# A change to a kernel

A Trainium2 kernel in raw Bass. Each change is traced through the code before it is run; then its result is given, and at the end why.

## The inputs

From the reference program:

~~~python
kernel_name = 'mk_gnn_resnorm_d2_gnn_r64_1c672e'
~~~

The reference program's inputs, by name, type and shape:

~~~text
x: float32 [50000, 128]
src: int32 [12500]
dst: int32 [12500]
L0_gnn_W1: float32 [128, 256]
L0_gnn_b1: float32 [256]
L0_gnn_W2: float32 [256, 128]
L0_gnn_b2: float32 [128]
L1_gnn_weight: float32 [4, 128, 128]
L1_gnn_w_ih: float32 [384, 128]
L1_gnn_w_hh: float32 [384, 128]
L1_gnn_b_ih: float32 [384]
L1_gnn_b_hh: float32 [384]
~~~

## The kernel

This version passes the check below. Parts that the changes do not touch are left out, as marked.

~~~python
import concourse.bass as bass
from concourse import mybir
from contextlib import ExitStack
def gcn_resnorm_ggnn_resnorm(
    nc: bass.Bass,
    x: bass.AP, src: bass.AP, dst: bass.AP,
    W1: bass.AP, b1: bass.AP, W2: bass.AP, b2: bass.AP,
    gw: bass.AP, w_ih: bass.AP, w_hh: bass.AP, b_ih: bass.AP, b_hh: bass.AP,
    out: bass.AP,
):
    f32 = mybir.dt.float32
    bf16 = mybir.dt.bfloat16
# ... lines 13 to 21 left out
    JD = 8
    DW = P * JD
    D = -(-N // DW)
# ... lines 25 to 41 left out
    def node_rows(t, e):
        return t[base(e):base(e) + DW, :].rearrange("(p j) f -> p j f", j=JD)
    def blocks_c(i):
        return min(JC, NT - i * JC)
# ... lines 46 to 63 left out
    def hop2(d, part):
        i, at = divmod(d - H2 - part, 2)
        return i if at == 0 and 0 <= i < NC else None
# ... lines 67 to 70 left out
    with ctx:
# ... lines 72 to 85 left out
        W12 = sb("W12", [P, P])
# ... lines 87 to 143 left out
        xT = sb("xT", [P, DW])
        xr = [sb(f"xr{i}", [P, JD, P]) for i in range(2)]
        z1 = sb("z1", [P, JD, P])
        xn = sb("xn", [P, JD, P])
        xf = sb("xf", [P, JD, P])
        vO = [sb(f"vO{i}", [P, JD, P]) for i in range(2)]
        stg = [sb(f"stg{i}", [P, JD, P]) for i in range(2)]
# ... lines 151 to 165 left out
        class Norm:
            def __init__(self, tag):
                self.st = sb("st" + tag, [P, JD, 6])
                self.ag = sb("ag" + tag, [P, JD, 2])
                self.rs = sb("rs" + tag, [P, JD])
                self.nm = sb("nm" + tag, [P, JD])
                self.stats = sem("stats_ready_" + tag)
                self.aggr = sem("aggr_ready_" + tag)
                self.rstd = sem("rstd_ready_" + tag)
                self.nmr = sem("nmr_ready_" + tag)
        ln1, ln2, lnG = Norm("1"), Norm("2"), Norm("G")
# ... lines 177 to 185 left out
        MU = bank("pM")
# ... lines 187 to 215 left out
        gated_ready = sem("gated_ready")
# ... lines 217 to 219 left out
        xT_ready = sem("xT_ready")
        zmm_filled = sem("zmm_filled")
# ... lines 222 to 224 left out
        xn_ready = sem("xn_ready")
        st_xn = sem("st_xn")
        x1_filled = sem("x1_filled")
        x1_ready = sem("x1_ready")
        t_filled = [sem(f"t{k}_filled") for k in range(1, 5)]
        e_ready = [sem(f"e{k}_ready") for k in range(1, 4)]
        st_stg = [sem("st_stg0"), sem("st_stg1")]
        ld_xf = sem("ld_xf")
        v_ready = sem("v_ready")
# ... lines 234 to 301 left out
        def _(sp):
# ... lines 303 to 306 left out
            def store_rows(d, k):
                e, n = (d if k == 1 else d - 1), stage(d, k)
                sp.wait_ge(e_ready[k - 1], e + 1)
# ... lines 310 to 313 left out
            def store_xn(e):
                sp.wait_ge(xn_ready, e + 1)
                sp.dma_start(node_rows(tx[0], e), xn[:, :, :]).then_inc(st_xn, 16)
            def store_out(e):
# ... lines 318 to 320 left out
                sp.dma_start(node_rows(out, e), vO[e % 2][:, :, :]).then_inc(st_out[e % 2], 16)
# ... lines 322 to 351 left out
            for d in range(D + 2):
                if 1 <= d <= D:
                    if d >= 2:
                        sp.wait_ge(v_ready, d - 1)
# ... lines 356 to 360 left out
                if i is not None:
                    sp.wait_ge(zD_ready, i + 1)
                    sp.dma_start(edge_rows(tz, NS, i * JC, blocks_c(i)), zD[:, 0:blocks_c(i), :]).then_inc(st_zD, 16)
                i = hop2(d, 0)
                if i is not None:
# ... lines 366 to 368 left out
                    sp.dma_start(zDr[:, 0:blocks_c(i), :], edge_rows(tz, NS, i * JC, blocks_c(i))).then_inc(ld_zD, 16)
# ... lines 370 to 372 left out
                    sp.dma_start(xdr[:, 0:blocks_c(i), :], edge_rows(xd_d, 0, i * JC, blocks_c(i))).then_inc(ld_xd, 16)
# ... lines 374 to 380 left out
                if i is not None:
                    sp.wait_ge(g_xd, 16 * (min(i * JC + JC, NT)))
                    sp.dma_start(edge_rows(xd_d, 0, i * JC, blocks_c(i)), xdA[i % 2][:, 0:blocks_c(i), :]).then_inc(st_xd[i % 2], 16)
                i = hop1(d)
                if i is not None:
                    sp.wait_ge(zs_ready, i + 1)
                    sp.dma_start(edge_rows(tz, 0, i * JC, blocks_c(i)), zs[:, 0:blocks_c(i), :]).then_inc(st_zs, 16)
# ... lines 388 to 391 left out
                i = hop2(d, 2)
                if i is not None:
                    sp.wait_ge(xn0_ready, i + 1)
                    sp.dma_start(edge_rows(tx[0], N, i * JC, blocks_c(i)), xn0[:, 0:blocks_c(i), :]).then_inc(st_xn0, 16)
# ... lines 396 to 416 left out
        def _(pool):
# ... lines 418 to 422 left out
            def rstd(ln, n, count, normed, before):
                pool.wait_ge(ln.aggr, n + 1)
# ... lines 425 to 449 left out
            def first_source(i):
                t, n = i * JC, blocks_c(i)
# ... lines 452 to 454 left out
                gather(recS, rec[:, :], srcI, t, n, s_recg, t)
                pool.wait_ge(m_filled, max(i - 1, 0))
                gather(xsA[i % 2], x[:, :], srcI, t, n, g_xs)
            def first_own(i):
                t, n = i * JC, blocks_c(i)
                pool.wait_ge(st_xd[i % 2], 16 * (i // 2))
                gather(xdA[i % 2], x[:, :], dstI, t, n, g_xd)
                pool.wait_ge(s_recg, 16 * (t + n))
                pool.wait_ge(g_xs, 16 * (t + n))
                nc.gpsimd.tensor_tensor(xsA[i % 2][:, 0:n, :], xsA[i % 2][:, 0:n, :],
                                        recS[:, t:t + n, 1].unsqueeze(2).broadcast_to([P, n, P]), ALU.mult).then_inc(ms_ready, 1)
                pool.wait_ge(g_xd, 16 * (t + n))
                pool.wait_ge(xddT_filled, max(i - 1, 0))
                nc.gpsimd.tensor_tensor(xddA[i % 2][:, 0:n, :], xdA[i % 2][:, 0:n, :],
                                        dinvD[:, t:t + n].unsqueeze(2).broadcast_to([P, n, P]), ALU.mult).then_inc(xdd_ready, 1)
            def second_rows(i):
                if i == 0:
                    pool.wait_ge(s_idx, 2)
                    pool.wait_ge(st_zs, 16 * NC)
                    pool.wait_ge(st_zD, 16 * NC)
                pool.wait_ge(m2_filled, i)
                gather(xs, tz[:, :], idxZ, i * JC, blocks_c(i), g_xs)
            def second_scaled(i):
                t, n = i * JC, blocks_c(i)
                pool.wait_ge(g_xs, 16 * (NT + t + n))
                nc.gpsimd.tensor_tensor(xs[:, 0:n, :], xs[:, 0:n, :],
                                        recS[:, t:t + n, 1].unsqueeze(2).broadcast_to([P, n, P]), ALU.mult).then_inc(ms_ready, 1)
            def kept(d, s):
                if d < SHARED or d >= D and s % 2 == 0 or d > D:
                    return
                n = step_no(d, s)
                h = x1T if s == 0 else hT[(d - s % 2) % 2]
                pool.wait_ge(z_ready, n + 1)
                pool.wait_ge(h_ready, n)
                nc.gpsimd.tensor_tensor(dS[:, :], zS[s % 2][:, :], h[:, :], ALU.mult).then_inc(zh_ready, 1)
            pool.wait_ge(s_const, 2)
            rstd(ln1, 0, JD, xn_ready, 0)
            pool.wait_ge(s_cols, 1)
# ... lines 493 to 505 stand in the diff
                if d == 4:
                    rec_scatter(3 * d + 1)
                i = hop1(d + 2)
                if i is not None:
                    first_source(i)
                i = hop2(d + 1, 0)
# ... lines 512 to 517 stand in the diff
                    rec_scatter(3 * d + 3)
                i = hop1(d + 2)
                if i is not None:
                    first_own(i)
# ... lines 522 to 528 stand in the diff
                    for a in range(2):
                        pool.wait_ge(st_out[a], 16 * ((D + 1 - a) // 2))
                for j in range(blocks_e(g)):
                    t = g * JE + j
                    nc.gpsimd.indirect_dma_start(
                        out=out[:, :], out_offset=bass.IndirectOffsetOnAxis(ap=scatI[:, t:t + 1], axis=0),
                        in_=group_rows(g)[:, j, :], in_offset=None, bounds_check=N - 1,
                        oob_is_err=False).then_inc(s_scat, 16)
            for l in range(LEVELS):
                if l == 0:
                    pool.wait_ge(m2_filled, NC)
                    pool.wait_ge(u2_ready, NC)
                    pool.wait_ge(st_xn, 16 * D)
                    pool.wait_ge(st_xn0, 16 * NC)
                else:
                    for a in range(2):
                        pool.wait_ge(st_stg[a], 16 * ((STAGED + 1 - a) // 2))
                        pool.wait_ge(st_edge[a], 16 * ((l * NG + 1 - a) // 2))
                for g in range(NG):
                    q = l * NG + g
                    if q >= 4:
                        pool.wait_ge(me_filled, q - 3)
                    gather(xsE[q % 4], tx[l][:, :], idxX, g * JE, blocks_e(g), g_edge[q % 4])
                    if l == LEVELS - 1 and g >= 11:
                        scatter(g - 11)
            for g in range(NG - 11, NG):
                scatter(g)
        @block.tensor
        def _(pe):
            def turn(to, rows, count, signal):
                for j in range(count):
                    ins = nc.tensor.transpose(to[:, j * P:(j + 1) * P], rows[:, j, :], ident[:, :])
                ins.then_inc(signal, 1)
            def back(to, cols, count, signal):
                for j in range(count):
                    ins = nc.tensor.transpose(to[:, j * P:(j + 1) * P], cols[:, j * P:(j + 1) * P], ident[:, :])
                ins.then_inc(signal, 1)
            def rows_by(to, left, right, count, signal):
                for j in range(count):
                    ins = nc.tensor.matmul(to[:, j * P:(j + 1) * P], left[:, j * P:(j + 1) * P], right[:, :],
                                           start=True, stop=True)
                ins.then_inc(signal, 1)
# ... lines 571 to 595 left out
            turn(MU, xr[0], JD, xt_filled)
            pe.wait_ge(s_wready, 1)
            pe.wait_ge(xT_ready, 1)
            rows_by(MU, xT, W12, JD, zmm_filled)
# ... lines 600 to 603 left out
            turn(MU, xr[1], JD, xt_filled)
# ... lines 605 to 610 left out
            pe.wait_ge(xn_ready, 1)
            pe.wait_ge(xT_ready, 2)
            turn(MU, xn, JD, x1_filled)
            def between(d, s):
                i = hop1(d)
                if s == 1 and i is not None:
# ... lines 617 to 619 left out
                    turn(MG, xsA[i % 2], blocks_c(i), m_filled)
                i = hop2(d, 0)
                if s == 1 and i is not None:
# ... lines 623 to 625 left out
                    elif i == 1:
# ... lines 627 to 629 left out
                    turn(MG, xs, blocks_c(i), m2_filled)
                i = hop2(d, 3)
                if s == 1 and i is not None:
                    pe.wait_ge(xn0_ready, i + 1)
                    if i + 1 < NC:
                        pe.wait_ge(g_ready, i + 2)
                    else:
                        pe.wait_ge(hE_ready, i)
                    turn(MG, xn0, blocks_c(i), xnT_filled)
            def after(d, s):
                i = hop1(d)
                if i is not None:
                    n = blocks_c(i)
                    if s == 1:
                        pe.wait_ge(mT_ready, i + 1)
                        rows_by(MG, mT, W12, n, zs_filled)
                    if s == 2:
                        pe.wait_ge(xdd_ready, i + 1)
                        pe.wait_ge(zs_ready, i + 1)
                        turn(MG, xddA[i % 2], n, xddT_filled)
                    if s == 3:
                        pe.wait_ge(self_ready, i + 1)
                        rows_by(MG, mT, W12, n, zD_filled)
                i = hop2(d, 0)
                if s == 2 and i is not None:
                    pe.wait_ge(agg_ready, NC + i + 1)
                    back(MG, agg[(NC + i) % 2], blocks_c(i), aggT_filled)
            def reset(d, s, h):
                n = step_no(d, s)
                if n:
                    pe.wait_ge(t_ready, n)
                    if (d, s) in ((0, 2), (1, 0), (D, 1), (D, 3)):
                        pe.wait_ge(z_ready, n)
                gate(U[s % 2], 0, h, r_filled)
            def new(d, s, h):
                n = step_no(d, s)
                if n:
                    pe.wait_ge(z_ready, n)
                gate(U[1 - s % 2], 2, h, n_filled)
            def update(d, s, h):
                pe.wait_ge(r_ready, step_no(d, s) + 1)
                gate(U[s % 2], 1, h, z_filled)
            for d in range(D + 2):
# ... lines 673 to 680 stand in the diff
                if d < D:
                    update(d, 0, x1T)
                    after(d, 0)
                if d >= 2:
# ... lines 685 to 691 stand in the diff
                    h = hT[(d - 1) % 2]
                    pe.wait_ge(h_ready, done(d - 1, 1))
                    reset(d, 1, h)
                    between(d, 1)
                    new(d, 1, h)
                    if d >= 2:
                        pe.wait_ge(v_ready, d - 1)
                    else:
                        pe.wait_ge(zadd_ready, d + 2)
                    back(MU, h, JD, t_filled[1])
                    update(d, 1, h)
                    after(d, 1)
                if d < D:
                    h = hT[d % 2]
                    pe.wait_ge(h_ready, done(d, 0))
                    reset(d, 2, h)
                    if d:
                        pe.wait_ge(e_ready[1], d)
                    else:
                        pe.wait_ge(zadd_ready, d + 2)
                    if d + 2 < D:
                        pe.wait_ge(ld_xr[d % 2], 16 * (d // 2 + 2))
                        turn(MU, xr[d % 2], JD, xt_filled)
                    new(d, 2, h)
                    update(d, 2, h)
                    if d + 2 < D:
                        pe.wait_ge(xT_ready, d + 3)
                    back(MU, h, JD, t_filled[0])
                    after(d, 2)
                if 1 <= d <= D:
# ... lines 722 to 748 stand in the diff
                if q >= 2:
                    pe.wait_ge(scan_ready, q - 1)
                else:
                    pe.wait_ge(hE_ready, NC)
                turn(MG[:, a * 512:(a + 1) * 512], xsE[q % 4], blocks_e(g), me_filled)
            def rows_of(q):
                g, a = q % NG, q % 2
                pe.wait_ge(h_ready, DENSE + q + 1)
                pe.wait_ge(t_ready, DENSE + q + 1)
                back(U[1][:, a * 512:(a + 1) * 512], hE[:, g * GS:g * GS + blocks_e(g) * P], blocks_e(g), te_filled)
            for l in range(LEVELS):
                sums(l * NG)
                for g in range(NG):
                    q, w = l * NG + g, blocks_e(g) * P
                    a = q % 2
                    h, m = hE[:, g * GS:g * GS + w], aggE[a][:, 0:w]
                    side = slice(a * 512, a * 512 + w)
                    pe.wait_ge(scan_ready, q + 1)
                    if q >= 2:
                        pe.wait_ge(z_ready, DENSE + q - 1)
                    else:
                        pe.wait_ge(t_ready, DENSE)
                    nc.tensor.matmul(U[0][:, side], whT[:, 0:P], h, start=True, stop=False)
                    nc.tensor.matmul(U[0][:, side], wlT[:, l, 0:P], m, start=False, stop=True).then_inc(r_filled, 1)
                    if q < 2:
                        pe.wait_ge(z_ready, DENSE)
                    elif q - 2 < (LEVELS - 1) * NG:
                        pe.wait_ge(ee_ready, q - 1)
                    else:
                        pe.wait_ge(vE_ready, q - 1 - (LEVELS - 1) * NG)
                    nc.tensor.matmul(U[1][:, side], whT[:, 2 * P:3 * P], h, start=True, stop=True).then_inc(n_filled, 1)
                    if q >= 2:
                        pe.wait_ge(in_ready, q - 1)
                    else:
                        pe.wait_ge(v_ready, D)
                    nc.tensor.matmul(MU[:, side], wlT[:, l, 2 * P:3 * P], m, start=True, stop=True).then_inc(in_filled, 1)
                    pe.wait_ge(r_ready, DENSE + q + 1)
                    nc.tensor.matmul(U[0][:, side], whT[:, P:2 * P], h, start=True, stop=False)
                    nc.tensor.matmul(U[0][:, side], wlT[:, l, P:2 * P], m, start=False, stop=True).then_inc(z_filled, 1)
                    if g == 0:
                        sums(q + 1)
                    else:
                        rows_of(q - 1)
                    if g + 2 < NG:
                        sums(q + 2)
                rows_of(l * NG + NG - 1)
        @block.scalar
        def _(act):
            def sigmoid(to, of, bias):
                return nc.scalar.activation(to, of, ACT.Sigmoid, bias=bias)
            def reset(d, s):
                n = step_no(d, s)
                act.wait_ge(r_filled, n + 1)
                before = n - (1 if (d, s) in ((0, 2), (1, 0), (D, 1), (D, 3)) else 2)
                if before >= 0:
                    act.wait_ge(h_ready, before + 1)
                sigmoid(rS[s % 2][:, :], U[s % 2][:, :], brz[:, 0:1]).then_inc(r_ready, 1)
            def tanh(d, s):
                act.wait_ge(t_ready, step_no(d, s) + 1)
                nc.scalar.activation(rS[s % 2][:, :], rS[s % 2][:, :], ACT.Tanh, bias=b3[:, 0, 2:3]).then_inc(tanh_ready, 1)
# ... lines 809 to 814 stand in the diff
                if e:
                    act.wait_ge(zmm_filled, e)
                nc.scalar.activation(xT[:, :], MU[:, :], ACT.Identity).then_inc(xT_ready, 1)
            def sig(e):
                act.wait_ge(zadd_ready, e + 1)
                nc.scalar.activation(z1[:, :, :], z1[:, :, :], ACT.Sigmoid).then_inc(sig_ready, 1)
            def norm1(e, part):
                if part == 0:
                    act.wait_ge(ln1.nmr, e + 1)
                    if e:
                        act.wait_ge(st_xn, 16 * e)
                        act.wait_ge(x1_filled, e)
                for j in range(part * 4, part * 4 + 4):
                    ins = nc.scalar.activation(xn[:, j, :], z1[:, j, :], ACT.Identity,
                                               scale=ln1.rs[:, j:j + 1], bias=ln1.nm[:, j:j + 1])
                if part == 1:
                    ins.then_inc(xn_ready, 1)
            def x1(e):
                act.wait_ge(x1_filled, e + 1)
                if e:
                    act.wait_ge(h_ready, done(e - 1, 0))
                nc.scalar.activation(x1T[:, :], MU[:, :], ACT.Identity).then_inc(x1_ready, 1)
            def staged(d, k):
                e, n = (d if k == 1 else d - 1), stage(d, k)
                act.wait_ge(t_filled[k - 1], e + 1)
                if n >= 2:
                    act.wait_ge(st_stg[n % 2], 16 * (n // 2))
                nc.scalar.activation(flat(stg[n % 2][:, :, :]), MU[:, :], ACT.Identity).then_inc(e_ready[k - 1], 1)
            def norm2(e, part):
                if part == 0:
                    act.wait_ge(ln2.nmr, e + 1)
                v = vO[e % 2]
                for j in range(part * 4, part * 4 + 4):
                    ins = nc.scalar.activation(v[:, j, :], v[:, j, :], ACT.Identity,
                                               scale=ln2.rs[:, j:j + 1], bias=ln2.nm[:, j:j + 1])
                if part == 1:
                    ins.then_inc(o_ready, 1)
            def norm_g(i, part):
                n = blocks_c(i)
                if part == 0:
                    act.wait_ge(lnG.nmr, i + 1)
                    if i:
                        act.wait_ge(st_xn0, 16 * i)
                        act.wait_ge(xnT_filled, i)
                for j in range(part * n // 2, (part + 1) * n // 2):
                    ins = nc.scalar.activation(xn0[:, j, :], z0[:, j, :], ACT.Identity,
                                               scale=lnG.rs[:, j:j + 1], bias=lnG.nm[:, j:j + 1])
                if part == 1:
                    ins.then_inc(xn0_ready, 1)
            turned(0)
            sig(0)
            turned(1)
            norm1(0, 0)
            norm1(0, 1)
            x1(0)
# ... lines 870 to 882 stand in the diff
                if i is not None:
                    act.wait_ge(m_filled, i + 1)
                    if i:
                        act.wait_ge(zD_filled, i)
                    w = blocks_c(i) * P
                    nc.scalar.activation(mT[:, 0:w], MG[:, 0:w], ACT.Identity).then_inc(mT_ready, 1)
                i = hop2(d, 3)
                if i is not None:
                    act.wait_ge(xnT_filled, i + 1)
                    if i == 0:
                        for a in range(2):
# ... lines 894 to 902 stand in the diff
                    update(d, 1)
                i = hop2(d, 1)
                if i is not None:
# ... lines 906 to 939 stand in the diff
                act.wait_ge(te_filled, q + 1)
                if q >= 2:
                    act.wait_ge(st_edge[a], 16 * (q // 2))
                else:
                    act.wait_ge(st_stg[0], 16 * ((STAGED + 1) // 2))
                nc.scalar.activation(flat(stE[a][:, 0:blocks_e(g), :]), U[1][:, a * 512:a * 512 + w],
                                     ACT.Identity).then_inc(ee_ready, 1)
            def deviations(k):
                act.wait_ge(epsE_ready, k + 1)
                if k:
                    act.wait_ge(rsE_ready, k)
                n = batch_blocks(k)
                nc.scalar.activation(sdE[:, 0:n], agE[:, 0:n, 1], ACT.Sqrt).then_inc(sdE_ready, 1)
            def last_norm(g):
                k, j0 = batch_of(g)
                act.wait_ge(nmE_ready, k + 1)
                v = group_rows(g)
                for j in range(blocks_e(g)):
                    ins = nc.scalar.activation(v[:, j, :], v[:, j, :], ACT.Identity,
                                               scale=rsE[k % 2][:, j0 + j:j0 + j + 1], bias=nmE[k % 2][:, j0 + j:j0 + j + 1])
                ins.then_inc(oE_ready, 1)
            for l in range(LEVELS):
                for g in range(NG):
                    q, w = l * NG + g, blocks_e(g) * P
                    a = q % 2
                    act.wait_ge(r_filled, DENSE + q + 1)
                    act.wait_ge(h_ready, DENSE + max(q - 1, 0))
                    sigmoid(rE[a][:, 0:w], U[0][:, a * 512:a * 512 + w], brz[:, 0:1]).then_inc(r_ready, 1)
                    act.wait_ge(in_ready, q + 1)
                    nc.scalar.activation(rE[a][:, 0:w], rE[a][:, 0:w], ACT.Tanh, bias=b3[:, 0, 2:3]).then_inc(tanh_ready, 1)
                    act.wait_ge(z_filled, DENSE + q + 1)
                    if q >= 2:
                        act.wait_ge(gated_ready, DENSE + q - 1)
                    sigmoid(zE[a][:, 0:w], U[0][:, a * 512:a * 512 + w], brz[:, 1:2]).then_inc(z_ready, 1)
                    if l < LEVELS - 1:
                        if g:
                            out_of(q - 1)
                        continue
# ... lines 978 to 990 left out
        def _(dve):
# ... lines 992 to 1016 left out
            V.tensor_copy(W12[:, :], MG[:, 0:P])
# ... lines 1018 to 1022 left out
            def stats(ln, n, rows, j0, j1, total):
                for j in range(j0, j1):
                    ins = V.bn_stats(ln.st[:, j, :], rows[:, j, :])
                if j1 == total:
                    ins.then_inc(ln.stats, 1)
            def aggr(ln, n, count):
                dve.wait_ge(ln.stats, n + 1)
                if n:
                    dve.wait_ge(ln.nmr, n)
                for j in range(count):
                    ins = V.bn_aggr(ln.ag[:, j, :], ln.st[:, j, :])
                ins.then_inc(ln.aggr, 1)
            def zadd(e):
                dve.wait_ge(zmm_filled, e + 1)
                if e:
                    dve.wait_ge(xn_ready, e)
                V.tensor_tensor(z1[:, :, :], MU[:, :].rearrange("p (j f) -> p j f", j=JD),
                                cb2_bc[:, :].unsqueeze(1).broadcast_to([P, JD, P]), ALU.add).then_inc(zadd_ready, 1)
            def u(e):
                dve.wait_ge(sig_ready, e + 1)
                V.tensor_tensor(z1[:, :, :], z1[:, :, :], xr[e % 2][:, :, :], ALU.add).then_inc(u_ready, 1)
            def stats1(e):
                dve.wait_ge(u_ready, e + 1)
                stats(ln1, e, z1, 0, JD, JD)
# ... lines 1047 to 1052 left out
            def new_state(e, k, between=None):
# ... lines 1054 to 1056 left out
                h, to, new, z = x1T if k == 0 else hT[e % 2], hT[e % 2], rS[s % 2], zS[s % 2]
                dve.wait_ge(tanh_ready, n + 1)
                if d >= SHARED:
                    dve.wait_ge(z_ready, n + 1)
                    V.scalar_tensor_tensor(out=new[:, :], in0=z[:, :], scalar=1.0, in1=new[:, :],
                                           op0=ALU.subtract, op1=ALU.mult).then_inc(gated_ready, 1)
                    if between is not None:
                        between()
                    dve.wait_ge(gated_ready, n + 1)
                    dve.wait_ge(zh_ready, shared_no(n))
                else:
                    if n:
                        dve.wait_ge(h_ready, n)
                    V.tensor_tensor(dS[:, :], h[:, :], new[:, :], ALU.subtract).then_inc(diff_ready, 1)
                    if between is not None:
# ... lines 1072 to 1074 left out
                    V.tensor_tensor(dS[:, :], dS[:, :], z[:, :], ALU.mult).then_inc(gated_ready, 1)
                    dve.wait_ge(gated_ready, n + 1)
                if k:
                    dve.wait_ge(t_filled[k - 1], e + 1)
                elif e >= 2:
                    dve.wait_ge(t_filled[3], e - 1)
                V.tensor_tensor(to[:, :], dS[:, :], new[:, :], ALU.subtract if d >= SHARED else ALU.add).then_inc(h_ready, 1)
            def residual(e):
# ... lines 1083 to 1086 left out
                V.scalar_tensor_tensor(out=flat(vO[e % 2][:, :, :]), in0=flat(xf[:, :, :]), scalar=2.0, in1=MU[:, :],
                                       op0=ALU.mult, op1=ALU.add).then_inc(v_ready, 1)
# ... lines 1089 to 1130 left out
            def segment(i, number, of, first):
                w, to = blocks_c(i) * P, agg[number % 2]
# ... lines 1133 to 1140 left out
            def zs_rows(i):
                n = blocks_c(i)
# ... lines 1143 to 1147 left out
            def own(i):
                w = blocks_c(i) * P
# ... lines 1150 to 1153 left out
            def zD_rows(i):
# ... lines 1155 to 1157 left out
                for j in range(blocks_c(i)):
# ... lines 1159 to 1162 left out
            def second_sum(i):
                dve.wait_ge(m2_filled, i + 1)
                if i >= 2:
                    dve.wait_ge(aggT_filled, i - 1)
                elif i == 0:
                    dve.wait_ge(self_ready, NC)
                segment(i, NC + i, MG, i * JC * P)
            def second_self(i):
                dve.wait_ge(aggT_filled, i + 1)
                dve.wait_ge(ld_zD, 16 * (i + 1))
                if i:
                    dve.wait_ge(xn0_ready, i)
                else:
                    dve.wait_ge(st_zD, 16 * NC)
                for j in range(blocks_c(i)):
                    t = i * JC + j
                    ins = V.scalar_tensor_tensor(out=z0[:, j, :], in0=zDr[:, j, :], scalar=dinvD[:, t:t + 1],
                                                 in1=MG[:, j * P:(j + 1) * P], op0=ALU.mult, op1=ALU.add)
                ins.then_inc(g_ready, 1)
            def second_bias(i):
                dve.wait_ge(g_ready, i + 1)
                for j in range(blocks_c(i)):
                    t = i * JC + j
                    ins = V.scalar_tensor_tensor(out=z0[:, j, :], in0=z0[:, j, :], scalar=dinvD[:, t:t + 1],
                                                 in1=b2_bc[:, :], op0=ALU.mult, op1=ALU.add)
                ins.then_inc(gb_ready, 1)
            def second_add(i):
                n = blocks_c(i)
                dve.wait_ge(sig2_ready, i + 1)
                dve.wait_ge(ld_xd, 16 * (i + 1))
                V.tensor_tensor(z0[:, 0:n, :], z0[:, 0:n, :], xdr[:, 0:n, :], ALU.add).then_inc(u2_ready, 1)
            def second_stats(i):
                dve.wait_ge(u2_ready, i + 1)
                stats(lnG, i, z0, 0, blocks_c(i), blocks_c(i))
            edges_runs()
            zadd(0)
            edges_carried()
            u(0)
            stats1(0)
            aggr(ln1, 0, JD)
# ... lines 1203 to 1214 stand in the diff
                if d < D:
                    new_state(d, 0, (lambda: residual(d - 2)) if d >= 2 else None)
# ... lines 1217 to 1236 stand in the diff
                if d < D:
                    gates_in(d, 2)
                i = hop1(d)
                if i is not None:
                    zs_rows(i)
# ... lines 1242 to 1257 stand in the diff
                if i is not None:
                    own(i)
# ... lines 1260 to 1269 stand in the diff
                g, a, w = q % NG, q % 2, blocks_e(q % NG) * P
                dve.wait_ge(me_filled, q + 1)
                if q >= 2:
                    dve.wait_ge(z_filled, DENSE + q - 1)
                else:
                    dve.wait_ge(aggT_filled, NC)
                if q:
                    dve.wait_ge(scan_ready, q)
                start = 0.0 if g == 0 else aggE[1 - a][:, GS - 1:GS]
                V.tensor_tensor_scan(aggE[a][:, 0:w], contB[:, g * GS:g * GS + w], MG[:, a * 512:a * 512 + w], start,
                                     ALU.mult, ALU.add).then_inc(scan_ready, 1)
            def last_rows(g):
                q, w = (LEVELS - 1) * NG + g, blocks_e(g) * P
                dve.wait_ge(te_filled, q + 1)
                dve.wait_ge(ld_xnE[g % 2], 16 * (g // 2 + 1))
                V.scalar_tensor_tensor(out=hE[:, g * GS:g * GS + w], in0=flat(xnE[g % 2][:, 0:blocks_e(g), :]),
                                       scalar=2.0, in1=U[1][:, q % 2 * 512:q % 2 * 512 + w],
                                       op0=ALU.mult, op1=ALU.add).then_inc(vE_ready, 1)
            def last_stats(g):
                (k, j0), v = batch_of(g), group_rows(g)
                dve.wait_ge(vE_ready, g + 1)
                for j in range(blocks_e(g)):
                    ins = V.bn_stats(stE_[:, j0 + j, :], v[:, j, :])
                if g != BE[k][-1]:
                    return
                ins.then_inc(statsE_ready, 1)
                dve.wait_ge(statsE_ready, k + 1)
                if k:
                    dve.wait_ge(sdE_ready, k)
                n = batch_blocks(k)
                for j in range(n):
                    ins = V.bn_aggr(agE[:, j, :], stE_[:, j, :])
                ins.then_inc(varE_ready, 1)
                dve.wait_ge(varE_ready, k + 1)
                V.tensor_scalar(agE[:, 0:n, 1], agE[:, 0:n, 1], EPS, None, ALU.add).then_inc(epsE_ready, 1)
            def last_scale(k):
                n = batch_blocks(k)
                dve.wait_ge(sdE_ready, k + 1)
# ... lines 1308 to 1318 left out
            for l in range(LEVELS):
                scan(l * NG)
                for g in range(NG):
# ... lines 1322 to 1330 left out
                    V.tensor_tensor(rE[a][:, 0:w], rE[a][:, 0:w], MU[:, a * 512:a * 512 + w], ALU.add).then_inc(in_ready, 1)
# ... lines 1332 to 1339 left out
                    V.tensor_tensor(dE[a][:, 0:w], dE[a][:, 0:w], zE[a][:, 0:w], ALU.mult).then_inc(gated_ready, 1)
                    dve.wait_ge(gated_ready, n + 1)
# ... lines 1342 to 1371 left out
~~~

## The check

Each version is built for the chip and then run in the instruction-level simulator with its race detector on. The run must end, and the outputs must be finite and agree with the reference within bounds. A version can fail by a data race, a semaphore race, a deadlock, NaN or inf, wrong values, a read of memory that it has not written, or a refusal by the build. The simulator fills memory that was never written with NaN and refuses most reads of bytes that still belong to an earlier tile.

## Change 1, to the kernel above

~~~diff
--- before.py
+++ after.py
@@ -493,13 +493,13 @@
             pool.wait_ge(s_recinit, 16)
             rec_scatter(0)
             for d in range(D + 2):
+                kept(d, 0)
                 i = hop2(d, 2)
                 if i is not None:
                     rstd(lnG, i, blocks_c(i), xn0_ready, i)
-                kept(d, 0)
+                kept(d, 1)
                 if d + 1 < D:
                     rstd(ln1, d + 1, JD, xn_ready, d + 1)
-                kept(d, 1)
                 if d < 4:
                     rec_scatter(3 * d + 1)
                     rec_scatter(3 * d + 2)
@@ -512,6 +512,7 @@
                 if i is not None:
                     second_rows(i)
                 kept(d, 2)
+                kept(d, 3)
                 if d >= 2:
                     rstd(ln2, d - 2, JD, o_ready, d - 2)
                 if d < 4:
@@ -522,7 +523,6 @@
                 i = hop2(d + 1, 0)
                 if i is not None:
                     second_scaled(i)
-                kept(d, 3)
             def scatter(g):
                 pool.wait_ge(oE_ready, g + 1)
                 if g == 0:
@@ -673,8 +673,8 @@
                 if d < D:
                     pe.wait_ge(x1_ready, d + 1)
                     reset(d, 0, x1T)
-                if d == 0:
-                    pe.wait_ge(xT_ready, 2)
+                if d + 1 < D:
+                    pe.wait_ge(xT_ready, d + 2)
                     rows_by(MU, xT, W12, JD, zmm_filled)
                 if d < D:
                     new(d, 0, x1T)
@@ -685,7 +685,7 @@
                     pe.wait_ge(h_ready, done(d - 2, 3))
                     if d + 1 < D:
                         pe.wait_ge(zadd_ready, d + 2)
-                    else:
+                    elif d >= D:
                         pe.wait_ge(e_ready[2], d - 1)
                     back(MU, hT[d % 2], JD, t_filled[3])
                 if 1 <= d <= D:
@@ -722,27 +722,22 @@
                     h = hT[(d - 1) % 2]
                     pe.wait_ge(h_ready, done(d - 1, 2))
                     reset(d, 3, h)
-                if d + 1 < D:
-                    pe.wait_ge(xn_ready, d + 2)
-                    pe.wait_ge(e_ready[0], d + 1)
-                    turn(MU, xn, JD, x1_filled)
-                if 1 <= d <= D:
-                    new(d, 3, h)
-                    if d + 1 < D:
-                        pe.wait_ge(x1_ready, d + 2)
-                    elif d < D:
+                    if d < D:
                         pe.wait_ge(e_ready[0], d + 1)
                     else:
                         pe.wait_ge(e_ready[1], d)
                     back(MU, h, JD, t_filled[2])
-                    update(d, 3, h)
-                    after(d, 3)
-                if d + 2 < D:
+                    new(d, 3, h)
+                if d + 1 < D:
+                    pe.wait_ge(xn_ready, d + 2)
                     if d:
                         pe.wait_ge(e_ready[2], d)
                     else:
-                        pe.wait_ge(x1_ready, 2)
-                    rows_by(MU, xT, W12, JD, zmm_filled)
+                        pe.wait_ge(e_ready[0], 1)
+                    turn(MU, xn, JD, x1_filled)
+                if 1 <= d <= D:
+                    update(d, 3, h)
+                    after(d, 3)
             def sums(q):
                 g, a = q % NG, q % 2
                 pe.wait_ge(g_edge[q % 4], edge_gathered(q))
@@ -809,6 +804,8 @@
             def update(d, s):
                 n = step_no(d, s)
                 act.wait_ge(z_filled, n + 1)
+                if n:
+                    act.wait_ge(gated_ready, n)
                 sigmoid(zS[s % 2][:, :], U[s % 2][:, :], brz[:, 1:2]).then_inc(z_ready, 1)
             def turned(e):
                 act.wait_ge(xt_filled, e + 1)
@@ -870,13 +867,16 @@
             for d in range(D + 2):
                 if d < D:
                     reset(d, 0)
-                if d == 0:
-                    sig(1)
+                if d >= 3:
+                    norm2(d - 3, 0)
+                if d + 1 < D:
+                    sig(d + 1)
                 if d < D:
                     tanh(d, 0)
                     update(d, 0)
-                if d >= 3:
-                    norm2(d - 3, 1)
+                i = hop2(d, 2)
+                if i is not None:
+                    norm_g(i, 0)
                 if 1 <= d <= D:
                     reset(d, 1)
                 i = hop1(d)
@@ -894,9 +894,8 @@
                             act.wait_ge(st_xd[a], 16 * ((NC + 1 - a) // 2))
                     w = blocks_c(i) * P
                     nc.scalar.activation(hE[:, i * JC * P:i * JC * P + w], MG[:, 0:w], ACT.Identity).then_inc(hE_ready, 1)
-                i = hop2(d, 2)
-                if i is not None:
-                    norm_g(i, 0)
+                if d >= 3:
+                    norm2(d - 3, 1)
                 if 1 <= d <= D:
                     tanh(d, 1)
                     staged(d, 2)
@@ -906,34 +905,30 @@
                     act.wait_ge(gb_ready, i + 1)
                     n = blocks_c(i)
                     nc.scalar.activation(z0[:, 0:n, :], z0[:, 0:n, :], ACT.Sigmoid).then_inc(sig2_ready, 1)
-                if d + 1 < D:
-                    norm1(d + 1, 0)
+                i = hop2(d, 2)
+                if i is not None:
+                    norm_g(i, 1)
                 if d < D:
                     reset(d, 2)
                 if d + 2 < D:
                     turned(d + 2)
+                if d + 1 < D:
+                    norm1(d + 1, 0)
                 if d < D:
                     tanh(d, 2)
                     update(d, 2)
+                    staged(d, 1)
                 if d + 1 < D:
                     norm1(d + 1, 1)
-                if d < D:
-                    staged(d, 1)
                 if 1 <= d <= D:
                     reset(d, 3)
+                    staged(d, 3)
+                    tanh(d, 3)
                 if d + 1 < D:
                     x1(d + 1)
-                i = hop2(d, 2)
-                if i is not None:
-                    norm_g(i, 1)
                 if 1 <= d <= D:
-                    tanh(d, 3)
-                    staged(d, 3)
                     update(d, 3)
-                if d >= 2:
-                    norm2(d - 2, 0)
-                if d + 2 < D:
-                    sig(d + 2)
+            norm2(D - 1, 0)
             norm2(D - 1, 1)
             def out_of(q):
                 g, a, w = q % NG, q % 2, blocks_e(q % NG) * P
@@ -1203,12 +1198,10 @@
             edges_degrees()
             edges_columns()
             for d in range(D + 2):
-                if d == 0:
-                    zadd(1)
+                if d + 1 < D:
+                    zadd(d + 1)
                 if d < D:
                     gates_in(d, 0)
-                if d + 1 < D:
-                    u(d + 1)
                 i = hop1(d - 1)
                 if i is not None:
                     zD_rows(i)
@@ -1217,20 +1210,21 @@
                 elif d >= 2:
                     residual(d - 2)
                 if d + 1 < D:
-                    stats1(d + 1)
-                    aggr(ln1, d + 1, JD)
+                    u(d + 1)
                 i = hop2(d, 1)
                 if i is not None:
                     second_bias(i)
+                i = hop2(d, 2)
+                if i is not None:
+                    aggr(lnG, i, blocks_c(i))
                 if 1 <= d <= D:
                     gates_in(d, 1)
-                if d >= 2:
-                    dve.wait_ge(v_ready, d - 1)
-                    stats(ln2, d - 2, vO[d % 2], 0, JD, JD)
+                if d + 1 < D:
+                    stats1(d + 1)
                 if 1 <= d <= D:
                     new_state(d - 1, 2)
-                if d >= 2:
-                    aggr(ln2, d - 2, JD)
+                if d + 1 < D:
+                    aggr(ln1, d + 1, JD)
                 i = hop2(d, 0)
                 if i is not None:
                     second_sum(i)
@@ -1242,16 +1236,17 @@
                 i = hop2(d, 1)
                 if i is not None:
                     second_add(i)
-                    second_stats(i)
+                if d >= 2:
+                    dve.wait_ge(v_ready, d - 1)
+                    stats(ln2, d - 2, vO[d % 2], 0, JD // 2, JD)
                 if d < D:
                     new_state(d, 1)
                 i = hop1(d)
                 if i is not None:
                     dve.wait_ge(mT_ready, i + 1)
                     segment(i, i, mT, i * JC * P)
-                i = hop2(d, 1)
-                if i is not None:
-                    aggr(lnG, i, blocks_c(i))
+                if d >= 2:
+                    stats(ln2, d - 2, vO[d % 2], JD // 2, JD, JD)
                 if 1 <= d <= D:
                     gates_in(d, 3)
                 i = hop1(d)
@@ -1260,10 +1255,13 @@
                 i = hop2(d, 0)
                 if i is not None:
                     second_self(i)
+                i = hop2(d, 1)
+                if i is not None:
+                    second_stats(i)
                 if 1 <= d <= D:
                     new_state(d - 1, 3)
-                if d + 2 < D:
-                    zadd(d + 2)
+                if d >= 2:
+                    aggr(ln2, d - 2, JD)
                 if d == H1 + NC - 1:
                     tables()
             def scan(q):
~~~

### Trace

1. Hunks in order.
- Pool: `kept(d,0)` and `kept(d,1)` move ahead of the lnG and ln1 `rstd`. `kept(d,3)` moves ahead of ln2 `rstd`, `first_own` and `second_scaled`. Touches zS, dS, zh_ready.
- PE top: `rows_by(MU, xT…)` now runs in every trip with d+1<D, waiting xT_ready d+2. The wait before t_filled[3] becomes `elif d >= D`.
- PE tail: order is reset 3, back t_filled[2], new 3, turn xn, update 3. The late `rows_by` goes, and the MU waits change.
- ACT `update`: new wait gated_ready n.
- ACT loop: norm2(d-3,0), sig(d+1), norm_g, norm1, staged(d,1), staged(d,3), tanh(d,3) and x1 are reordered.
- DVE: zadd(d+1) moves to the trip top. u, stats1, aggr ln1, aggr lnG, the two halves of ln2 stats, second_stats and aggr ln2 move.

2. MU in PE, trip 0. The last write before the loop is `turn(MU, xn, JD, x1_filled)`. Its reader is x1(0), and `x1_ready, d + 1` = 1 is waited before rows_by. zmm for e=1 needs xT_ready 2, from turned(1) before the loop. The next MU write is turn(xr[0]) in the s=2 part, behind zadd_ready 2; zadd(1) is the first DVE action of trip 0. Then back t_filled[0] waits xT_ready 3. With s=3 absent, turn xn waits `e_ready[0], 1`, the reader of t_filled[0]. That chain is whole.

3. MU, middle trip d=5 (assuming D>7).
- rows_by follows x1_ready 6, the reader of trip 4's turn.
- back t_filled[3] waits zadd_ready 7; zadd(0..6) gives 7.
- back t_filled[1] waits v_ready 4; residual(3) is the fourth.
- turn xr waits e_ready[1] 5; staged(5,2) has e=4, so it makes 5.
- back t_filled[0] waits xT_ready 8, which is turned(7).
- back t_filled[2] waits e_ready[0] 6; staged(5,1) makes 6.
- turn xn waits e_ready[2] 5; staged(5,3) makes 5.
Trip 1 has no v, so it uses zadd_ready 3: zadd(2) now sits at the top of trip 1.

4. MU, the end. At d=D-1 there is no rows_by, and no wait for MU stands before back t_filled[3], only the one on h_ready. Is MU free? Trip D-2 ended with turn xn, whose reader x1(D-1) gives x1_ready D, waited at the head of D-1. At d=D the preceding content is t_filled[2] of trip D-1, read by staged(D-1,3), count D-1 = `d - 1`. Within D, t_filled[2] waits e_ready[1] D. At D+1 the wait is e_ready[2] D. The edge part then waits `v_ready, D`.

5. xT is overwritten by turned(d+2), which waits zmm_filled d+2. rows_by for e=0..d+1 gives exactly d+2, all issued by the top of trip d. The matmul that follows waits xT_ready d+3.

6. z1 cycle: zadd(d+1) waits xn_ready d+1, so norm1(d) has read z1. sig, u and stats1 follow by zadd_ready, sig_ready and u_ready, and norm1(d+1) follows nmr. u now comes after new_state(d,0). Does new_state(d,0) need anything beyond ACT's sig? It needs tanh(d,0), update(d,0) and kept(d,0), plus t_filled[3], and none waits for u.

7. Pool against DVE. aggr ln1(d+1) now follows new_state(d-1,2), which needs zh_ready from kept(d,1). Pool issues kept(d,1) before rstd ln1, so no loop. aggr lnG follows new_state(d,0), and kept(d,0) precedes rstd lnG. aggr ln2(d-2) follows new_state(d-1,3), and kept(d,3) precedes rstd ln2. All three moves are needed and all three are made.

8. ACT order for deadlock. norm_g(i,0) needs lnG.nmr: DVE new_state(d,0), then aggr lnG, with tanh(d,0) and update(d,0) already issued. norm1(d+1,0) needs ln1.nmr, after new_state(d-1,2), whose tanh(d,1) and update(d,1) precede it. staged(d,1) waits t_filled[0]: PE writes it after update(d,2) and xT_ready d+3, and turned(d+2) is earlier on ACT. PE's xn_ready d+2 is met by norm1(d+1,1), before reset(d,3) on ACT; PE's r_filled for that reset is issued before its xn wait. staged(d,3) precedes tanh(d,3); its t_filled[2] comes before new(d,3). x1(d+1) waits x1_filled before ACT's update(d,3); PE issues turn xn before update(d,3). No cycle.

9. The new gated_ready n wait. update of step n waits for the gating of step n-1. For update(d,2) that is new_state(d-1,2); for update(D,3) it is step (D,1). DVE issues each before the gates of step n finish. Every step increments gated_ready once, so the count fits. Pool's read of zS is covered too: reset of step n waits h_ready n-1, or h_ready n where the step before used the same buffer, and h_ready follows zh_ready.

10. U banks. ACT still has update(d,0), reset(d,1), update(d,1), reset(d,2), update(d,2), reset(d,3), update(d,3). `new` on the other bank waits z_ready n, and `reset` waits t_ready n. Delaying new(d,3) past a transpose changes neither bank's owner.

11. Norm buffers. ln2 stats are split 0..JD//2 and JD//2..JD. `if j1 == total` increments only on the second half, so ln2.stats rises once, and aggr waits d-1. The first half keeps the v_ready wait ahead of it. The statistics in lnG.st are written in the hop2(d,1) trip and aggregated one trip later. The next second_stats is one further trip on, later in the same DVE queue. z0 stays intact: second_self(i+1) waits xn0_ready i+1, after norm_g(i,1).

12. vO. norm2(d-3) writes vO[(d-3)%2] in trip d, while residual(d-2) and the stats use the other slot. rstd ln2(d-2) waits o_ready d-2, given by norm2(d-3,1) in the same trip. After the loop norm2(D-1,0) and (D-1,1) remain; norm2(D-2) ran at d=D+1. Each part occurs once.

13. Pool now holds first_own(hop1(d+2)) and second_scaled(hop2(d+1,0)) behind the end of DVE trip d. Their PE consumers are in trips d+2 and d+1, so these do not feed back. SP waits g_xd for a block whose trip offset is left out. Were it the block gathered in Pool trip d, with store_rows(d,2) placed after it, staged(d,3) could wait on st_stg and close a loop. The deciding SP lines are left out; the printed lines show no such loop.

14. staged order within a trip stays 2, 1, 3, so the stage numbers and the two stg slots keep their sequence. xn is overwritten only after st_xn and x1_filled of the previous e.

15. Weighing: the riskiest new access is the early rows_by into MU, closed by `pe.wait_ge(x1_ready, d + 1)`, with back t_filled[3] closed by zadd_ready d+2. No fault follows from the printed lines. The remaining doubt is a deadlock through the unseen SP order. The forecast is a pass.

Verdict before the run: it passes the check (chance of passing: 82 in 100).

### Result

The version passed the check. It also gave the right result on a Trainium2 chip.

## Why change 1 passed

A near version deadlocked:

~~~text
DeadlockException: Deadlock detected!
simulate(): machine quiescent with 21 timeline(s) still parked — deadlock:
  Core 0: PL waits for DVE, DVE waits for PL.
  Core 0: PL is stuck at I-2826 (EventSemaphore, just before kernel.py:427): aggr_ready_1 (Sem101) is 18 and must be >= 19. DVE I-20795 (BNStatsAggregate, kernel.py:1028) would add 1, but comes 10 instructions after I-20784, where DVE is stuck; 30 more instructions would add to it.
  Core 0: DVE is stuck at I-20784 (EventSemaphore, just before kernel.py:1076): zh_ready (Sem140) is 1 and must be >= 2. PL I-2835 (TensorTe
~~~

From that version to this one:

~~~diff
--- before.py
+++ after.py
@@ -494,11 +494,11 @@
             rec_scatter(0)
             for d in range(D + 2):
+                kept(d, 0)
                 i = hop2(d, 2)
                 if i is not None:
                     rstd(lnG, i, blocks_c(i), xn0_ready, i)
-                kept(d, 0)
+                kept(d, 1)
                 if d + 1 < D:
                     rstd(ln1, d + 1, JD, xn_ready, d + 1)
-                kept(d, 1)
                 if d < 4:
                     rec_scatter(3 * d + 1)
@@ -513,4 +513,5 @@
                     second_rows(i)
                 kept(d, 2)
+                kept(d, 3)
                 if d >= 2:
                     rstd(ln2, d - 2, JD, o_ready, d - 2)
@@ -523,5 +524,4 @@
                 if i is not None:
                     second_scaled(i)
-                kept(d, 3)
             def scatter(g):
                 pool.wait_ge(oE_ready, g + 1)
~~~

The easiest place to break is the circle between the Pool and Vector queues. In each trip from 1 to D - 2 DVE now runs `aggr(ln1, d + 1, JD)` after `new_state(d - 1, 2)`. For d >= SHARED that state waits `dve.wait_ge(zh_ready, shared_no(n))`, which only Pool's `kept` raises. The line that keeps it right is `kept(d, 1)`, placed before `rstd(ln1, d + 1, JD, xn_ready, d + 1)`.

In the near version it stood after. Pool stopped in `rstd` at `pool.wait_ge(ln.aggr, n + 1)`: aggr_ready_1 was 18 and needed 19, so n = 18 and d = 17. DVE stopped with zh_ready at 1, needing 2. The one increment made is that of `kept(17, 0)`, which stands before this `rstd`; the next one in Pool's order is `kept(17, 1)`, queued behind the stuck `rstd`. The missing aggregation stood 10 instructions behind DVE's stop.

The same rule, from the code, applies to `kept(d, 3)` ahead of `rstd(ln2, ...)`, since `aggr(ln2, d - 2, JD)` follows `new_state(d - 1, 3)`. It also applies to `kept(d, 0)` ahead of `rstd(lnG, ...)`. Neither of these two was run alone. The deciding rule is that each queue reaches its instructions in program order, so a wait must not stand before the increment that its own producer needs.

The trace in hindsight. The forecast was right. Step 7 decided it: "Pool issues kept(d,1) before rstd ln1, so no loop" names the exact pair in the near version's message, and its other two pairs follow from the code. Step 13 rested on left-out SP lines and left a possible loop through `store_rows` and the xd store open; the pass settles that no such deadlock occurs on this input. The MU counts of steps 3 and 4 recount correctly, with D>7 assumed in step 3.

To carry over. When an aggregation is moved behind a state update on one queue, check that the other queue issues the product which that update needs before its own wait on the aggregation. Do this for each moved pair, and from the trip where the shared branch begins.
